# A change to a kernel

A Trainium2 kernel in raw Bass. Each change is traced through the code before it is run; then its result is given, and at the end why.

## The inputs

From the reference program:

~~~python
kernel_name = 'mk_lm_tower_d1_tok_ids2048_r4_52a10f'
~~~

The reference program's inputs, by name, type and shape:

~~~text
x: int32 [8, 256]
L0_tok_embed_low: float32 [50257, 64]
L0_tok_project_up: float32 [512, 64]
L0_attn_W_in: float32 [1536, 512]
L0_attn_b_in: float32 [1536]
L0_attn_W_out: float32 [512, 512]
L0_attn_b_out: float32 [512]
L0_ffn_gate_cp: float32 [8134]
L0_ffn_up_cp: float32 [8134]
L0_ffn_down_cp: float32 [8134]
~~~

## The kernel

This version passes the check below. Parts that the changes do not touch are left out, as marked.

~~~python
# ... lines 1 to 6 stand in the diff
F32 = mybir.dt.float32
F32R = mybir.dt.float32r
U32 = mybir.dt.uint32
U8 = mybir.dt.uint8
ALU = mybir.AluOpType
ACT = mybir.ActivationFunctionType
AX = mybir.AxisListType
P = 128
HID = 512
INTER = 2048
BATCH, SEQ = 8, 256
TOKENS = BATCH * SEQ
RANK = 64
HEADS, HEAD_DIM = 16, 32
EPS = 1e-5
SCALE = float(HEAD_DIM) ** -0.5
MASKED = -1e30
BLOCK_TILES = 4
BLOCK = BLOCK_TILES * P
STEPS = TOKENS // BLOCK
TILES = TOKENS // P
KT = HID // P
MT = INTER // P
BLOCK_SEQS = BLOCK // SEQ
SEQ_TILES = SEQ // P
QUAD = P // HEAD_DIM
GROUPS_A = KT * BLOCK_SEQS
N_WEIGHTS = HID * INTER
N_CTRL = max(16, int(N_WEIGHTS / 128.9))
DEG = 4
# ... lines 37 to 42 left out
FEAT = 32
STACK = 3 * FEAT
U_SCALE = 64.0
GM = MT // GROUPS
# ... lines 47 to 69 left out
def _tables():
    interval, step = _grid()
    rows = interval.reshape(INTER, HID)
    first = rows[:, 0]
    ends = np.array([[np.searchsorted(r, r[0] + 1 + c) for c in range(WINDOWS)] for r in rows])
# ... lines 75 to 78 left out
    group = [[] for _ in range(GROUPS)]
# ... lines 80 to 88 left out
    spare = where >= HID
    where = np.where(spare, (where - HID + 1) * PITCH - 1, where)
    psi = np.zeros((4, INTER, SEGS, DEG))
    phi = np.zeros((5, INTER, WINDOWS))
    for n, i in enumerate(order):
# ... lines 94 to 97 left out
        for c in range(WINDOWS):
            h = start[g, c] + WIN
            if h < HID and rows[i, h] == first[i] + c:
# ... lines 101 to 104 left out
    for g in range(GROUPS):
        for t in range(KT):
            for r in range(P):
                h = where[t, r]
                if t == g and not spare[t, r]:
# ... lines 110 to 118 left out
    for g in range(GROUPS):
        for r in range(P):
            if spare[g, r]:
# ... lines 122 to 126 left out
            n = slice(g * INTER // GROUPS, (g + 1) * INTER // GROUPS)
            side[r, n] = rows[order[n], h] - first[order[n]] - c
# ... lines 129 to 135 left out
    low = np.floor(np.arange(INTER) * step).astype(np.int64)
    kind = low[tile].reshape(GROUPS, GM, P)
    d_starts = [min(int(kind[:, r].min()), D_SEGS - D_WIDE) for r in range(GM)]
    assert all(kind[:, r].max() + 1 < d_starts[r] + D_WIDE for r in range(GM))
    for m in range(MT):
        for r in range(P):
            i = tile[m, r]
            for x in range(2):
                k = low[i] + x
                at = DEG * (k - d_starts[m % GM])
                d_eval[at:at + DEG, m, x, r] = ((i - PITCH * k) / D_SCALE) ** np.arange(DEG)
            d_side[r, m] = interval.reshape(HID, INTER)[:, i] - d_first - low[i]
# ... lines 148 to 152 left out
    f32 = {
        "c_psi": by_partition(psi, 1), "c_phi": by_partition(phi, 1), "c_dpsi": by_partition(d_psi, 1),
        "c_mask": np.tile(causal, (1, QUAD)), "c_ident": np.eye(P),
# ... lines 156 to 162 left out
def _windows(points, starts, width, tiles):
    padded = np.concatenate([points[:1], points, np.repeat(points[-1:], D_WIN)])
    rows = np.stack([padded[s:s + width] for s in starts])
    return np.ascontiguousarray(rows.reshape(tiles, P, width).transpose(1, 0, 2).reshape(P, -1))
def build(nc, a, out, d_starts):
    with ExitStack() as top:
        banks = top.enter_context(nc.psum_tensor("banks", [P, 8, 512], F32))
        bank = [banks[:, n, :] for n in range(8)]
# ... lines 171 to 176 left out
        with ExitStack() as ctx:
            attention(nc, a, ctx, sems, banks, bank, h_all, ident, splines, norm2)
        with ExitStack() as ctx:
            ffn(nc, a, out, ctx, sems, bank, h_all, ident, splines, norm2)
# ... lines 181 to 187 left out
def apart(engine, tick):
    engine.sem_inc(tick, 1)
def attention(nc, a, ctx, sems, banks, bank, h_all, ident, splines, norm2):
    def sb(name, shape, dt=F32, where=ctx):
        return where.enter_context(nc.sbuf_tensor(name, shape, dt))
# ... lines 193 to 204 left out
    bias_qk = sb("bias_qk", [P, 2 * KT])
    bias_v = sb("bias_v", [P, KT])
    bias_out = sb("bias_out", [P, HID])
    mask = sb("mask", [P, QUAD * P], F32R)
# ... lines 209 to 211 left out
    with ExitStack() as prep:
# ... lines 213 to 215 left out
        mask_f = sb("mask_f", [P, QUAD * P], where=prep)
        parts = [(up_f[:, :], up_hi[:, :])] + [(win_f[:, k, :], win_hi[:, k, :]) for k in range(KT)] \
# ... lines 218 to 223 left out
        def _(sp):
# ... lines 225 to 234 left out
            sp.dma_start(bias_qk[:, :], a["b_qk"]).then_inc(const_in, 16)
# ... lines 236 to 239 left out
        def _(pool):
            pool.wait_ge(tok_in, 16)
            for n in range(TILES):
                pool.indirect_dma_start(
                    out=low_all[:, n, :], out_offset=None, in_=a["embed"],
# ... lines 245 to 247 left out
        def _(act):
            for n, (src, hi) in enumerate(parts):
                act.wait_ge(loaded, 16 * (2 + 2 * KT))
                act.activation(hi, src, ACT.Copy).then_inc(split_hi, 1)
# ... lines 252 to 255 left out
        def _(dve):
            for n, (src, hi, lo) in enumerate(rests):
                dve.wait_ge(split_hi, n + 1)
                dve.tensor_tensor(lo, src, hi.bitcast(F32), ALU.subtract).then_inc(split_lo, 1)
# ... lines 260 to 262 left out
    q_hi = sb("q_hi", [P, 2, BLOCK], F32R)
    q_lo = sb("q_lo", [P, 2, BLOCK], F32R)
    k_hi = sb("k_hi", [P, BLOCK_TILES, QUAD, P], F32R)
    k_lo = sb("k_lo", [P, BLOCK_TILES, QUAD, P], F32R)
    v = sb("v", [P, BLOCK_TILES, HID])
    p = sb("p", [P, 2, 3, QUAD, P])
# ... lines 269 to 271 left out
    row_max = sb("row_max", [P, 2, 2, QUAD])
    neg_max = sb("neg_max", [P, 2, 2, QUAD])
    sums = sb("sums", [P, 2, 2, QUAD])
    recips = sb("recips", [P, 2, 2, QUAD])
    stats = sb("stats", [P, BLOCK_TILES, 6])
    mean_var = sb("mean_var", [P, BLOCK_TILES, 2])
    var_eps = sb("var_eps", [P, BLOCK_TILES])
# ... lines 279 to 288 stand in the diff
    turn_bank = [bank[3], bank[4]]
# ... lines 290 to 303 stand in the diff
        pe.matmul(psum_out, hi_t, hi, start=first, stop=False)
# ... lines 305 to 315 stand in the diff
            pe.wait_ge(low2_ready, i + 1)
            for t in range(BLOCK_TILES):
                mm = pe.transpose(spare[:, t * P:(t + 1) * P], low2[:, t, :, :].rearrange("p a r -> p (a r)"),
                                  ident[:, :])
            mm.then_inc(low_mm, 1)
        def embed(i, t):
            if t == 0:
                pe.wait_ge(low_ready, i + 1)
            else:
                pe.wait_ge(h_copied, i * BLOCK_TILES + t)
            tk = slice(t * P, (t + 1) * P)
            pe.matmul(spare[:, :], low_t[:, tk], up_hi[:, :], start=True, stop=False)
            pe.matmul(spare[:, :], low_t[0:RANK, tk], up_lo[:, :], start=False, stop=True).then_inc(h_mm, 1)
        def turn_tokens(i, k):
            if k == 0:
                pe.wait_ge(x_ready, i * BLOCK_TILES + BLOCK_TILES)
            elif not first_step(i):
                pe.wait_ge(xt_done, i * KT + k)
            for t in range(BLOCK_TILES):
# ... lines 335 to 361 stand in the diff
                o = score_banks[:, n, :]
                tq = slice(sq * SEQ + q * P, sq * SEQ + (q + 1) * P)
                if q == k:
                    pe.matmul(o, ident_r[:, :], mask[:, :], start=True, stop=False)
                tk = sq * SEQ_TILES + k
                mm = split3(pe, o, q_hi[:, m % 2, tq], q_lo[:, m % 2, tq],
                            k_hi[:, tk, :, :].rearrange("p h k -> p (h k)"),
                            k_lo[:, tk, :, :].rearrange("p h k -> p (h k)"), q != k, True)
                if n != 1:
                    mm.then_inc(sc_mm, 1)
        def turn(i, g):
            pe.wait_ge(p_normal, i * GROUPS_A + g + 1)
            for n in range(3):
# ... lines 375 to 377 left out
                for hd in range(QUAD):
                    mm = pe.transpose(turn_bank[c % 2][:, hd * P:(hd + 1) * P], p[:, g % 2, n, hd, :], ident[:, :])
                mm.then_inc(pt_mm, 1)
        def values(i, g):
            m, sq = divmod(g, BLOCK_SEQS)
            cols = slice(m * P, (m + 1) * P)
            pe.wait_ge(pt_done, i * 3 * GROUPS_A + 3 * g + 3)
# ... lines 385 to 391 stand in the diff
            mm.then_inc(pv_mm, 1)
        def project_out(i, t):
            if t == 0:
                pe.wait_ge(p_ready, i * GROUPS_A + GROUPS_A)
            if t % SEQ_TILES == 0:
                pe.wait_ge(at_done, i * GROUPS_A + GROUPS_A - BLOCK_SEQS + t // SEQ_TILES + 1)
            tk = slice(t * P, (t + 1) * P)
            for k in range(KT):
                mm = split3(pe, out_bank[t][:, :], at_hi[:, k, tk], at_lo[:, k, tk],
                            wout_hi[:, k, :], wout_lo[:, k, :], k == 0, k == KT - 1)
# ... lines 402 to 446 stand in the diff
                pe.wait_ge(out_done, i * BLOCK_TILES + 2)
                scores(nxt, 0)
            project_out(i, 2)
            project_out(i, 3)
        low_turn(0)
        for t in range(BLOCK_TILES):
# ... lines 453 to 467 stand in the diff
    def _(act):
        def low(i):
            act.wait_ge(low_mm, i + 1)
            act.activation(low_t[:, :], spare[:, :], ACT.Copy).then_inc(low_hi, 1)
        def embedded(i, t):
            act.wait_ge(h_mm, i * BLOCK_TILES + t + 1)
            act.activation(x[:, t, :], spare[:, :], ACT.Copy).then_inc(h_copied, 1)
# ... lines 475 to 491 stand in the diff
                for q in range(SEQ_TILES):
                    blocks = slice(q, 2 * q + 1)
                    e = act.activation(p[:, g % 2, blocks, hd, :], score_banks[:, blocks, hd * P:(hd + 1) * P],
                                       ACT.Exp, bias=neg_max[:, g % 2, q, hd:hd + 1], scale=SCALE,
                                       accum_out=sums[:, g % 2, q, hd:hd + 1])
            e.then_inc(p_ready, 1)
        def attended(i, g):
            m, sq = divmod(g, BLOCK_SEQS)
            act.wait_ge(pv_mm, i * GROUPS_A + g + 1)
            for r in range(QUAD):
                rows = slice(r * HEAD_DIM, (r + 1) * HEAD_DIM)
                act.activation(by_tile(at_hi[rows, m, sq * SEQ:(sq + 1) * SEQ]), o_banks[rows, :, r * P:(r + 1) * P],
# ... lines 504 to 530 stand in the diff
        for t in range(BLOCK_TILES):
# ... lines 532 to 539 stand in the diff
        step(STEPS - 1, False)
# ... lines 541 to 548 stand in the diff
        def inverse_deviation(i):
            pool.wait_ge(stat_ready, i + 1)
            apart(pool, pool_tick)
            pool.tensor_scalar(var_eps[:, :], mean_var[:, :, 1], EPS, None, ALU.add).then_inc(pool_a, 1)
            pool.wait_ge(pool_a, i + 1)
            pool.tensor_tensor(rstd[:, :], var_eps[:, :], minus_half[:, :], ALU.pow).then_inc(rstd_ready, 1)
        def step(i, more):
            for g in range(GROUPS_A):
                pool.wait_ge(recip_ready, i * GROUPS_A + g + 1)
                for n in range(3):
                    part = p[:, g % 2, n, :, :]
                    ins = pool.tensor_tensor(part, part, recips[:, g % 2, min(n, 1), :].unsqueeze(2)
# ... lines 561 to 573 stand in the diff
            step(i, True)
        step(STEPS - 1, False)
        splines.coefficients(pool)
        norm2.rstd_of(pool, 0)
    @block.vector
    def _(dve):
        def look_up(i):
            dve.tensor_copy(low2[:, :, :, :], low_all[:, bass.ds(i * BLOCK_TILES, BLOCK_TILES), :].unsqueeze(2)
                            .broadcast_to([P, BLOCK_TILES, 2, RANK])).then_inc(low2_ready, 1)
        def low(i):
# ... lines 584 to 593 stand in the diff
                st = dve.bn_aggr(mean_var[:, t, :], stats[:, t, :])
            st.then_inc(stat_ready, 1)
        def normalise(i):
            dve.wait_ge(rstd_ready, i + 1)
            for t in range(BLOCK_TILES):
                dve.wait_ge(h_kept, i * BLOCK_TILES + t + 1)
                dve.tensor_scalar(x[:, t, :], x[:, t, :], mean_var[:, t, 0:1], rstd[:, t:t + 1], ALU.subtract,
                                  ALU.mult).then_inc(x_ready, 1)
        def tokens_lo(i, k):
# ... lines 603 to 628 stand in the diff
                src = score_banks[:, q:2 * q + 1, :].rearrange("p b (h k) -> p h b k", h=QUAD)
                dve.tensor_reduce(row_max[:, g % 2, q, :], src, AX.XY, ALU.max).then_inc(max_read, 1)
            dve.wait_ge(max_read, i * 2 * GROUPS_A + 2 * g + 2)
            dve.tensor_scalar(neg_max[:, g % 2, :, :], row_max[:, g % 2, :, :], -SCALE, None,
                              ALU.mult).then_inc(max_ready, 1)
        def over_sums(i, g):
            dve.wait_ge(p_ready, i * GROUPS_A + g + 1)
            dve.reciprocal(recips[:, g % 2, :, :], sums[:, g % 2, :, :]).then_inc(recip_ready, 1)
        def turned(i, g):
            for n in range(3):
                c = 3 * g + n
                dve.wait_ge(pt_mm, i * 3 * GROUPS_A + c + 1)
                dve.tensor_copy(pt[:, g % 2, n, :], turn_bank[c % 2][:, :]).then_inc(pt_done, 1)
        def attended(i, g):
            m, sq = divmod(g, BLOCK_SEQS)
            for r in range(QUAD):
                rows = slice(r * HEAD_DIM, (r + 1) * HEAD_DIM)
                own = slice(sq * SEQ, (sq + 1) * SEQ)
                dve.wait_ge(at_hi_done, (i * GROUPS_A + g) * QUAD + r + 1)
                ins = dve.scalar_tensor_tensor(
                    out=by_tile(at_lo[rows, m, own]), in0=o_banks[rows, :, r * P:(r + 1) * P],
                    scalar=bias_v[rows, m:m + 1], in1=by_tile(at_hi[rows, m, own]).bitcast(F32),
                    op0=ALU.add, op1=ALU.subtract)
            ins.then_inc(at_done, 1)
        def add_out(i, t):
            dve.wait_ge(out_mm, i * BLOCK_TILES + t + 1)
            row = h_all[:, bass.ds(i * BLOCK_TILES + t, 1), :].rearrange("p a n -> p (a n)")
            dve.tensor_tensor(row, out_bank[t][:, :], row, ALU.add).then_inc(out_done, 1)
        def step(i, more):
# ... lines 658 to 696 stand in the diff
                maxima(nxt, 0)
            add_out(i, 2)
            add_out(i, 3)
# ... lines 700 to 711 stand in the diff
            step(i, True)
        step(STEPS - 1, False)
    @block.sync
    def _(sp):
        sp.wait_ge(proj_done, STEPS * JOBS)
# ... lines 717 to 722 left out
def flat(t):
    names = " ".join("abcd"[:len(t.shape) - 1])
    return t[(slice(None),) * len(t.shape)].rearrange(f"p {names} -> p ({names})")
def weighted(engine, link, term, dst, points_of, table_of, taps, shape):
    t = term[:, 0:int(np.prod(shape))].rearrange("p (a b c) -> p a b c", a=shape[0], b=shape[1])
    link(engine.tensor_tensor(dst, points_of(0), table_of(0), ALU.mult))
# ... lines 729 to 734 stand in the diff
    stats = sb("stats2", [P, BLOCK_TILES, 6])
    mean_var = sb("mean_var2", [P, BLOCK_TILES, 2])
    var_eps = sb("var_eps2", [P, BLOCK_TILES])
    minus_half = sb("minus_half2", [P, BLOCK_TILES])
    rstd = sb("rstd2", [P, BLOCK_TILES])
    stat_ready, rstd_ready, x_ready, dve_a, pool_a, dve_tick, pool_tick = sems(
        "stat_ready2", "rstd_ready2", "x_ready2", "dve_a2", "pool_a2", "dve_tick2", "pool_tick2")
    def h_row(i, t):
        return h_all[:, bass.ds(i * BLOCK_TILES + t, 1), :].rearrange("p a n -> p (a n)")
    def moments_of(dve, i):
        for t in range(BLOCK_TILES):
            dve.bn_stats(stats[:, t, :], h_row(i, t)).then_inc(dve_a, 1)
        for t in range(BLOCK_TILES):
            dve.wait_ge(dve_a, i * BLOCK_TILES + t + 1)
            apart(dve, dve_tick)
            ins = dve.bn_aggr(mean_var[:, t, :], stats[:, t, :])
        ins.then_inc(stat_ready, 1)
    def normalise(dve, i, x):
# ... lines 753 to 755 left out
        for t in range(BLOCK_TILES):
            row = h_row(i, t)
# ... lines 758 to 767 left out
            for dst, src in pieces:
                ins = dve.tensor_scalar(dst, src, mean_var[:, t, 0:1], rstd[:, t:t + 1], ALU.subtract, ALU.mult)
            ins.then_inc(x_ready, 1)
    def rstd_of(pool, i):
        if first_step(i):
            pool.memset(minus_half[:, :], -0.5)
        pool.wait_ge(stat_ready, i + 1)
        apart(pool, pool_tick)
# ... lines 776 to 782 stand in the diff
        self.size = 0
        with ExitStack() as ctx:
            def sb(name, shape, dt=F32):
                self.size += 4 * int(np.prod(shape[1:]))
                return ctx.enter_context(nc.sbuf_tensor(name, shape, dt))
            def twice(name, shape):
                loaded = raw(nc, name + "_in", shape)
                return loaded, sb(name, shape, F32R)
            self.d_side = sb("d_side", [P, MT, HID // 4], U32)
            self.psi = sb("psi", [P, 4, MT, SEGS, DEG])
            self.phi = sb("phi", [P, 5, MT, WINDOWS])
            self.points = {w: sb(f"{w}_points", [P, MT, G_WIN]) for w in NAMES}
            self.d_eval_in, self.d_eval = twice("d_eval", [STACK, MT, 2, P])
            self.d_psi = sb("d_psi", [P, 4, KT, D_SEGS, DEG])
            assert 4 * 4 * INTER <= self.size
            self.d_points = sb("d_points", [P, KT, D_WIN])
            self.d_coef = sb("d_coef", [P, KT, D_SEGS * DEG])
            self.term = sb("term", [P, MT * MOM])
            self.coef = {w: sb(f"{w}_coef", [P, MT, FEAT]) for w in NAMES}
            assert 4 * (4 * INTER + BLOCK_TILES * HID) <= self.size
            self.evaluate_in, self.evaluate = twice("evaluate", [STACK, GROUPS, 2, P])
            self.side = sb("side", [P, INTER // 4], U32)
            self.d_thrice = sb("d_thrice", [P, GM, KT, 3, FEAT])
            self.d_stack = sb("d_stack", [STACK, GM, HID], F32R)
        self.a, self.d_starts = a, d_starts
        self.table_in, self.eval_in, self.matrices_ready, self.d_coef_done, self.d_laid_out, self.coef_done, self.link = sems(
            "table_in", "eval_in", "matrices_ready", "d_coef_done", "d_laid_out", "coef_done", "gen_a")
# ... lines 810 to 819 left out
    def as_parts(self, act):
        act.wait_ge(self.eval_in, 16 * 4)
        for src, dst in ((self.evaluate_in, self.evaluate), (self.d_eval_in, self.d_eval)):
            act.activation(flat(dst), flat(src), ACT.Copy).then_inc(self.matrices_ready, 1)
        act.wait_ge(self.d_coef_done, 1)
        for r, first in enumerate(self.d_starts):
            act.activation(self.d_thrice[:, r, :, :, :], self.d_coef[:, :, DEG * first:DEG * first + FEAT]
                           .unsqueeze(2).broadcast_to([P, KT, 3, FEAT]), ACT.Copy).then_inc(self.d_laid_out, 1)
    def coefficients(self, pool):
# ... lines 829 to 833 left out
        pool.sem_inc(self.d_coef_done, 1)
# ... lines 835 to 842 left out
        pool.sem_inc(self.coef_done, 1)
def ffn(nc, a, out, ctx, sems, bank, h_all, ident, splines, norm2):
    def sb(name, shape, dt=F32, where=ctx):
        return where.enter_context(nc.sbuf_tensor(name, shape, dt))
# ... lines 847 to 861 left out
    (xt_mm, xt_hi_done, xt_done, feat_mm, feat_hi, feat_done, gu_mm, silu_done, prod_done, act_hi_done, act_done,
# ... lines 863 to 865 left out
    h_row, x_ready = norm2.h_row, norm2.x_ready
    LN_AT, BASIS_AT = 9, 14
    with ExitStack() as gen:
# ... lines 869 to 875 left out
        for w in NAMES:
            for g in range(GROUPS):
                n = slice(g * INTER // GROUPS, (g + 1) * INTER // GROUPS)
# ... lines 879 to 881 left out
        def schedule(turn, job):
            for t in range(GM):
                turn(t)
            for j in range(len(jobs)):
                if j % 2 == 0 and GM + j // 2 < len(turns):
                    turn(GM + j // 2)
                job(j)
        def rest_done(j):
            return (lo_vector, j // 3 + 1) if j % 3 == 2 else (lo_pool, j + 1 - (j + 1) // 3)
        def rest(engine, j):
            engine.wait_ge(hi_done, j + 1)
            engine.tensor_tensor(jobs[j][5], w_f[:, j % W_BUFS, :], jobs[j][4].bitcast(F32),
                                 ALU.subtract).then_inc(rest_done(j)[0], 1)
        block = gen.enter_context(nc.Block())
        @block.sync
        def _(sp):
# ... lines 898 to 900 left out
        def _(pe):
            def turn(t):
# ... lines 903 to 908 left out
                for n, rows in enumerate(turns[t][0]):
                    mm = pe.transpose(bank[t % 2][0:STACK, n * P:(n + 1) * P],
                                      rows.rearrange("p c f -> p (c f)"), ident[:, :])
                mm.then_inc(turn_mm, 1)
            def job(j):
                t, coefs, matrices = jobs[j][0:3]
                pe.wait_ge(far_lo, t + 1)
                if j >= 3:
                    pe.wait_ge(picked, j - 2)
                for x in range(2):
                    mm = pe.matmul(bank[2 + 2 * (j % 3) + x][:, :], matrices[:, x, :], coefs, start=True, stop=True)
                mm.then_inc(evaluated, 1)
            pe.wait_ge(splines.matrices_ready, 2)
            schedule(turn, job)
        @block.scalar
        def _(act):
            def turn(t):
                act.wait_ge(turn_mm, t + 1)
                act.activation(turns[t][1], bank[t % 2][0:STACK, :], ACT.Copy).then_inc(far_hi, 1)
# ... lines 928 to 932 left out
            def job(j):
                act.wait_ge(evaluated, j + 1)
                if j >= W_BUFS:
                    act.wait_ge(*rest_done(j - W_BUFS))
                act.activation(w_f[:, j % W_BUFS, :], bank[2 + 2 * (j % 3)][:, :], ACT.Copy).then_inc(copied, 1)
                if j > 0:
                    copy_hi(j - 1)
                if j == LN_AT - 2:
                    act.wait_ge(turn_mm, GM + GROUPS)
                    lay_out("up")
# ... lines 943 to 946 left out
            schedule(turn, job)
            copy_hi(len(jobs) - 1)
        @block.vector
        def _(dve):
            def turn(t):
                low = slice(2 * FEAT, STACK)
                dve.wait_ge(far_hi, t + 1)
                dve.tensor_tensor(turns[t][1][low, :], bank[t % 2][low, :], turns[t][1][low, :].bitcast(F32),
                                  ALU.subtract).then_inc(far_lo, 1)
            def job(j):
                dve.wait_ge(copied, j + 1)
                dve.copy_predicated(w_f[:, j % W_BUFS, :], jobs[j][3],
                                    bank[3 + 2 * (j % 3)][:, :]).then_inc(picked, 1)
                if j > 0 and (j - 1) % 3 == 2:
                    rest(dve, j - 1)
                if j == LN_AT:
                    dve.wait_ge(laid_out, len(NAMES))
                    norm2.normalise(dve, 0, x)
                if j == BASIS_AT:
                    dve.wait_ge(basis_in, 32)
                    for src, dst in ((basis_hi_in, basis_hi), (basis_lo_in, basis_lo)):
                        dve.tensor_copy(flat(dst), flat(src))
            dve.wait_ge(splines.eval_in, 16 * 4)
            schedule(turn, job)
            rest(dve, len(jobs) - 1)
        @block.gpsimd
        def _(pool):
# ... lines 974 to 979 left out
    acc = bank[0:4]
    front = bank[4:8]
    block = ctx.enter_context(nc.Block())
    @block.tensor
    def _(pe):
        def turn(i, g):
            for t in range(BLOCK_TILES):
                mm = pe.transpose(front[g][:, t * P:(t + 1) * P], x[:, t, g * P:(g + 1) * P], ident[:, :])
            mm.then_inc(xt_mm, 1)
        def step(i, more):
            pe.wait_ge(xt_done, i * KT + KT)
            for g in range(GROUPS):
                for k in range(KT):
                    for n, (w, y) in enumerate(((basis_hi, xt_hi), (basis_hi, xt_lo), (basis_lo, xt_hi))):
# ... lines 994 to 996 left out
            def gate_up(m):
# ... lines 998 to 1004 left out
                cols = slice(m * P, (m + 1) * P)
                for n, w in enumerate(NAMES):
                    o = front[2 * (m % 2) + n][:, :]
                    pe.matmul(o, near_hi[w][:, cols], xt_hi[:, g, :], start=True, stop=False)
                    pe.matmul(o, near_lo[w][:, cols], xt_hi[:, g, :], start=False, stop=False)
                    pe.matmul(o, near_hi[w][:, cols], xt_lo[:, g, :], start=False, stop=False)
                    mm = pe.matmul(o, far[w][:, cols], feat[:, g, :], start=False, stop=True)
                mm.then_inc(gu_mm, 1)
            def down(m):
                pe.wait_ge(act_done, i * MT + m + 1)
                for t in range(BLOCK_TILES):
                    tk = slice(t * P, (t + 1) * P)
# ... lines 1017 to 1019 left out
                    pe.matmul(acc[t][:, :], act_hi[:, m % 2, tk], down_hi[:, m, :], start=first, stop=False)
                    pe.matmul(acc[t][:, :], act_lo[:, m % 2, tk], down_hi[:, m, :], start=False, stop=False)
                    mm = pe.matmul(acc[t][:, :], act_hi[:, m % 2, tk], down_lo[:, m, :], start=False, stop=last)
                mm.then_inc(down_mm, 1)
            for m in range(MT + 2):
                if m < MT:
                    gate_up(m)
                elif more:
                    n = m - MT
                    if n == 0:
                        pe.wait_ge(x_ready, (i + 1) * BLOCK_TILES + BLOCK_TILES)
# ... lines 1031 to 1035 left out
        pe.wait_ge(x_ready, BLOCK_TILES)
# ... lines 1037 to 1043 left out
    def _(act):
        def turned(i, g):
            act.wait_ge(xt_mm, i * KT + g + 1)
            act.activation(xt_hi[:, g, :], front[g][:, :], ACT.Copy).then_inc(xt_hi_done, 1)
# ... lines 1048 to 1074 left out
    def _(pool):
        with pool.Fori(1, STEPS) as i:
            norm2.rstd_of(pool, i)
    @block.vector
    def _(dve):
        def turned(i, g):
            dve.wait_ge(xt_hi_done, i * KT + g + 1)
            dve.tensor_tensor(xt_lo[:, g, :], front[g][:, :], xt_hi[:, g, :].bitcast(F32),
                              ALU.subtract).then_inc(xt_done, 1)
        def step(i, more):
            for g in range(GROUPS):
                mid = slice(FEAT, 2 * FEAT)
                dve.wait_ge(feat_hi, i * GROUPS + g + 1)
                dve.tensor_tensor(feat[mid, g, :], front[g][mid, :], feat[mid, g, :].bitcast(F32),
                                  ALU.subtract).then_inc(feat_done, 1)
            def split_lo(m):
                dve.wait_ge(act_hi_done, i * MT + m + 1)
                dve.tensor_tensor(act_lo[:, m % 2, :], act_f[:, m % 2, :], act_hi[:, m % 2, :].bitcast(F32),
                                  ALU.subtract).then_inc(act_done, 1)
            for m in range(MT):
# ... lines 1095 to 1099 left out
                if more and m == MT // 2:
                    norm2.moments_of(dve, i + 1)
                if more and m == MT // 2 + 3:
                    norm2.normalise(dve, i + 1, x)
# ... lines 1104 to 1108 left out
            for t in range(BLOCK_TILES):
                dve.tensor_tensor(h_row(i, t), acc[t][:, :], h_row(i, t), ALU.add).then_inc(out_ready, 1)
# ... lines 1111 to 1117 left out
    def _(sp):
        rows = out.rearrange("b s d -> (b s) d")
        with sp.Fori(0, STEPS) as i:
            for t in range(BLOCK_TILES):
                sp.wait_ge(out_ready, i * BLOCK_TILES + t + 1)
                sp.dma_start(rows[bass.ds(i * BLOCK + t * P, P), :], h_row(i, t)).then_inc(stored, 16)
        sp.wait_ge(stored, 16 * TILES)
def kernel(x, L0_tok_embed_low, L0_tok_project_up, L0_attn_W_in, L0_attn_b_in, L0_attn_W_out, L0_attn_b_out,
           L0_ffn_gate_cp, L0_ffn_up_cp, L0_ffn_down_cp):
    import concourse.bacc as bacc
# ... lines 1128 to 1149 left out
~~~

## The check

Each version is built for the chip and then run in the instruction-level simulator with its race detector on. The run must end, and the outputs must be finite and agree with the reference within bounds. A version can fail by a data race, a semaphore race, a deadlock, NaN or inf, wrong values, a read of memory that it has not written, or a refusal by the build. The simulator fills memory that was never written with NaN and refuses most reads of bytes that still belong to an earlier tile.

## Change 1, to the kernel above

~~~diff
--- before.py
+++ after.py
@@ -1,6 +1,5 @@
 from contextlib import ExitStack
 from math import comb
-from types import SimpleNamespace
 import numpy as np
 import concourse.bass as bass
 from concourse import mybir
@@ -279,10 +278,10 @@
     minus_half = sb("minus_half", [P, BLOCK_TILES])
     rstd = sb("rstd", [P, BLOCK_TILES])
     (low2_ready, low_mm, low_hi, low_ready, h_mm, h_copied, h_kept, stat_ready, rstd_ready, x_ready, xt_mm, xt_hi_done,
-     xt_done, proj_mm, proj_hi, proj_done, sc_mm, max_read, max_ready, p_ready, recip_ready, p_normal, pt_mm,
+     xt_done, proj_mm, proj_hi, proj_done, k_ready, sc_mm, max_read, max_ready, p_ready, recip_ready, p_normal, pt_mm,
      pt_done, pv_mm, at_hi_done, at_done, out_mm, out_done, keys_clear, dve_a, pool_a, dve_tick, pool_tick) = sems(
         "low2_ready", "low_mm", "low_hi", "low_ready", "h_mm", "h_copied", "h_kept", "stat_ready", "rstd_ready",
-        "x_ready", "xt_mm", "xt_hi_done", "xt_done", "proj_mm", "proj_hi", "proj_done", "sc_mm", "max_read",
+        "x_ready", "xt_mm", "xt_hi_done", "xt_done", "proj_mm", "proj_hi", "proj_done", "k_ready", "sc_mm", "max_read",
         "max_ready", "p_ready", "recip_ready", "p_normal", "pt_mm", "pt_done", "pv_mm", "at_hi_done",
         "at_done", "out_mm", "out_done", "keys_clear", "dve_a", "pool_a", "dve_tick", "pool_tick")
     score_banks = banks[:, 0:3, :]
@@ -290,14 +289,13 @@
     o_banks = banks[:, 5:7, :]
     spare = bank[7]
     out_bank = [bank[0], bank[1], bank[3], bank[4]]
-    FIRST_JOBS = BLOCK_TILES + 2
-    JOBS = BLOCK_TILES + 2 * KT
+    ORDER = (("q", 0, bank[7]), ("k", 0, bank[7]), ("v", 0, bank[5]), ("v", 1, bank[6]), ("q", 1, bank[7]),
+             ("k", 1, bank[7]), ("v", 2, bank[5]), ("v", 3, bank[6]), ("q", 2, bank[7]), ("k", 2, bank[7]),
+             ("q", 3, bank[7]), ("k", 3, bank[7]))
+    JOBS = len(ORDER)
+    PLACE = {(what, n): j for j, (what, n, _) in enumerate(ORDER)}
+    WITH_GROUP = [PLACE[("q", 1)], PLACE[("k", 1)], PLACE[("q", 2)], PLACE[("k", 2)], PLACE[("q", 3)], PLACE[("k", 3)]]
     BLOCKS = ((0, 0), (1, 0), (1, 1))
-    def job(j):
-        if 2 <= j < FIRST_JOBS:
-            return j - 2, None, None, bank[(7, 5, 6, 5)[j - 2]]
-        m, is_k = divmod(j if j < 2 else j - BLOCK_TILES, 2)
-        return None, m, is_k, spare
     def xt_bank(i, k):
         return bank[k] if first_step(i) else spare
     def split3(pe, psum_out, hi_t, lo_t, hi, lo, first, last):
@@ -305,11 +303,9 @@
         pe.matmul(psum_out, lo_t, hi, start=False, stop=False)
         return pe.matmul(psum_out, hi_t, lo, start=False, stop=last)
     block = ctx.enter_context(nc.Block())
-    HIS = KT * (1 + QUAD)
+    HIS = KT * (1 + 2 * QUAD)
     LN_AT = 4
     XT_AT = 6
-    def copies(m, is_k):
-        return m * (1 + QUAD) + 1 + is_k * QUAD
     @block.tensor
     def _(pe):
         def low_turn(i):
@@ -335,27 +331,29 @@
                 mm = pe.transpose(xt_bank(i, k)[:, t * P:(t + 1) * P], x[:, t, k * P:(k + 1) * P], ident[:, :])
             mm.then_inc(xt_mm, 1)
         def project(i, j):
-            t, m, is_k, o = job(j)
+            what, m, o = ORDER[j]
             if j == 0:
                 pe.wait_ge(xt_done, i * KT + KT)
-            if j == 1 or j >= FIRST_JOBS:
-                pe.wait_ge(proj_done, i * JOBS + j)
-            if j == 5:
-                pe.wait_ge(proj_done, i * JOBS + 4)
             for k in range(KT):
-                if t is not None:
-                    tk, cols = slice(t * P, (t + 1) * P), slice(2 * HID, 3 * HID)
+                if what == "v":
+                    tk, cols = slice(m * P, (m + 1) * P), slice(2 * HID, 3 * HID)
                     mm = split3(pe, o[:, :], xt_hi[:, k, tk], xt_lo[:, k, tk],
                                 win_hi[:, k, cols], win_lo[:, k, cols], k == 0, k == KT - 1)
                 else:
-                    cols = slice(is_k * HID + m * P, is_k * HID + (m + 1) * P)
+                    at = (what == "k") * HID + m * P
+                    cols = slice(at, at + P)
                     mm = split3(pe, o[:, :], win_hi[:, k, cols], win_lo[:, k, cols],
                                 xt_hi[:, k, :], xt_lo[:, k, :], k == 0, k == KT - 1)
             mm.then_inc(proj_mm, 1)
+        def tile_read(i, what, n):
+            pe.wait_ge(proj_done, i * JOBS + PLACE[(what, n)] + 1)
         def scores(i, g):
             m, sq = divmod(g, BLOCK_SEQS)
             if sq == 0:
-                pe.wait_ge(proj_done, i * JOBS + (FIRST_JOBS + 2 * m if m else 2))
+                tile_read(i, "q", m)
+                pe.wait_ge(k_ready, i * KT + m + 1)
+            else:
+                tile_read(i, "k", m)
             if g > 0:
                 pe.wait_ge(p_ready, i * GROUPS_A + g)
             for n, (q, k) in enumerate(BLOCKS):
@@ -385,7 +383,7 @@
             if g > 0:
                 pe.wait_ge(at_done, i * GROUPS_A + g)
             else:
-                pe.wait_ge(proj_done, i * JOBS + FIRST_JOBS)
+                tile_read(i, "v", BLOCK_TILES - 1)
             for n, (q, k) in enumerate(BLOCKS):
                 mm = pe.matmul(o_banks[:, q, :], v[:, sq * SEQ_TILES + k, cols], pt[:, g % 2, n, :],
                                start=k == 0, stop=q == k)
@@ -402,45 +400,57 @@
             mm.then_inc(out_mm, 1)
         def step(i, more):
             nxt = i + 1
-            for j in range(2, FIRST_JOBS):
-                project(i, j)
             for g in range(GROUPS_A):
-                if g > 0:
+                if g == 0:
+                    project(i, PLACE[("v", 0)])
+                    if more:
+                        tile_read(i, "k", 0)
+                        low_turn(nxt)
+                    project(i, PLACE[("v", 1)])
+                    if more:
+                        pe.wait_ge(low_ready, nxt + 1)
+                    else:
+                        tile_read(i, "k", 0)
+                    project(i, PLACE[("q", 1)])
+                else:
                     scores(i, g)
-                if g < JOBS - FIRST_JOBS:
-                    if more and g == 1:
-                        pe.wait_ge(low_ready, nxt + 1)
-                    if more and 2 <= g <= 4:
-                        pe.wait_ge(h_copied, nxt * BLOCK_TILES + (1, 3, 4)[g - 2])
-                    project(i, FIRST_JOBS + g)
+                    if g < len(WITH_GROUP):
+                        before = ORDER[WITH_GROUP[g] - (3 if g == 2 else 1)]
+                        tile_read(i, before[0], before[1])
+                        if more and g % 2 == 1:
+                            pe.wait_ge(h_copied, nxt * BLOCK_TILES + (1, 3, 4)[g // 2])
+                        project(i, WITH_GROUP[g])
                 if g == 1 and not first_step(i):
                     pe.wait_ge(out_done, i * BLOCK_TILES)
                 if g >= 1:
                     turn(i, g - 1)
-                if more and g == 2:
-                    pe.wait_ge(proj_done, i * JOBS + FIRST_JOBS + g + 1)
-                    embed(nxt, 1)
+                if g == 1:
+                    tile_read(i, "v", 1)
+                    project(i, PLACE[("v", 2)])
+                    project(i, PLACE[("v", 3)])
+                if more and g in (2, 4):
+                    tile_read(i, "q", 1 + g // 2)
+                    embed(nxt, 1 if g == 2 else 3)
                 if more and g >= XT_AT:
                     if g == XT_AT:
-                        pe.wait_ge(proj_done, i * JOBS + JOBS)
+                        tile_read(i, "k", KT - 1)
                     turn_tokens(nxt, 2 * (g - XT_AT))
                 if g >= 2:
                     values(i, g - 2)
-                if more and g in (0, 1, 3):
-                    pe.wait_ge(proj_done, i * JOBS + FIRST_JOBS + g + 1)
-                if more and g == 0:
-                    low_turn(nxt)
-                if more and 1 <= g <= 3:
-                    embed(nxt, (0, 2, 3)[g - 1])
+                if more and g in (0, 2):
+                    if g == 0:
+                        tile_read(i, "q", 1)
+                    embed(nxt, g)
                 if more and g >= XT_AT:
                     turn_tokens(nxt, 2 * (g - XT_AT) + 1)
-            if more:
-                project(nxt, 0)
             values(i, GROUPS_A - 2)
             if more:
-                project(nxt, 1)
+                project(nxt, PLACE[("q", 0)])
             turn(i, GROUPS_A - 1)
             project_out(i, 0)
+            if more:
+                tile_read(nxt, "q", 0)
+                project(nxt, PLACE[("k", 0)])
             project_out(i, 1)
             values(i, GROUPS_A - 1)
             if more:
@@ -453,15 +463,18 @@
             embed(0, t)
         for k in range(KT):
             turn_tokens(0, k)
-        project(0, 0)
-        project(0, 1)
+        project(0, PLACE[("q", 0)])
+        tile_read(0, "q", 0)
+        project(0, PLACE[("k", 0)])
         scores(0, 0)
         step(0, True)
         with pe.Fori(1, STEPS - 1) as i:
             step(i, True)
         step(STEPS - 1, False)
-    def head_keys(t, r):
-        return t[r * HEAD_DIM:(r + 1) * HEAD_DIM, :, r, :]
+    def head_keys(t, r, sq):
+        return t[r * HEAD_DIM:(r + 1) * HEAD_DIM, sq * SEQ_TILES:(sq + 1) * SEQ_TILES, r, :]
+    def copies(m, sq, r):
+        return m * (1 + 2 * QUAD) + 1 + sq * QUAD + r + 1
     def by_tile(ap):
         return ap.rearrange("p (t k) -> p t k", k=P)
     @block.scalar
@@ -475,17 +488,20 @@
         def tokens_hi(i, k):
             act.wait_ge(xt_mm, i * KT + k + 1)
             act.activation(xt_hi[:, k, :], xt_bank(i, k)[:, :], ACT.Copy).then_inc(xt_hi_done, 1)
-        def projected(i, j):
-            _, m, is_k, src = job(j)
+        def queries(i, m):
+            j = PLACE[("q", m)]
             act.wait_ge(proj_mm, i * JOBS + j + 1)
-            b = bias_qk[:, is_k * KT + m:is_k * KT + m + 1]
-            if not is_k:
-                act.activation(q_hi[:, m % 2, :], src[:, :], ACT.Identity, bias=b).then_inc(proj_hi, 1)
-            else:
-                for r in range(QUAD):
-                    rows = slice(r * HEAD_DIM, (r + 1) * HEAD_DIM)
-                    act.activation(head_keys(k_hi, r), by_tile(src[rows, :]), ACT.Identity,
-                                   bias=b[rows, :]).then_inc(proj_hi, 1)
+            act.activation(q_hi[:, m % 2, :], ORDER[j][2][:, :], ACT.Identity,
+                           bias=bias_qk[:, m:m + 1]).then_inc(proj_hi, 1)
+        def keys(i, m, sq):
+            j = PLACE[("k", m)]
+            act.wait_ge(proj_mm, i * JOBS + j + 1)
+            if sq > 0:
+                act.wait_ge(k_ready, i * KT + m + 1)
+            for r in range(QUAD):
+                rows = slice(r * HEAD_DIM, (r + 1) * HEAD_DIM)
+                act.activation(head_keys(k_hi, r, sq), by_tile(ORDER[j][2][rows, sq * SEQ:(sq + 1) * SEQ]),
+                               ACT.Identity, bias=bias_qk[rows, KT + m:KT + m + 1]).then_inc(proj_hi, 1)
         def exponentials(i, g):
             act.wait_ge(max_ready, i * GROUPS_A + g + 1)
             for hd in range(QUAD):
@@ -504,27 +520,32 @@
                                ACT.Identity, bias=bias_v[rows, m:m + 1]).then_inc(at_hi_done, 1)
         def step(i, more):
             nxt = i + 1
+            if more:
+                low(nxt)
             for g in range(GROUPS_A):
                 exponentials(i, g)
-                if g < JOBS - FIRST_JOBS:
-                    projected(i, FIRST_JOBS + g)
-                if more and g == 2:
-                    embedded(nxt, 1)
+                if g < len(WITH_GROUP):
+                    if g % 2 == 0:
+                        queries(i, 1 + g // 2)
+                    else:
+                        keys(i, 1 + g // 2, 0)
+                if more and g in (2, 4):
+                    embedded(nxt, 1 if g == 2 else 3)
                 if more and g >= XT_AT:
                     tokens_hi(nxt, 2 * (g - XT_AT))
                 if g >= 2:
                     attended(i, g - 2)
-                if more and g == 0:
-                    low(nxt)
-                if more and 1 <= g <= 3:
-                    embedded(nxt, (0, 2, 3)[g - 1])
+                if g < len(WITH_GROUP) and g % 2 == 1:
+                    keys(i, 1 + g // 2, 1)
+                if more and g in (0, 2):
+                    embedded(nxt, g)
                 if more and g >= XT_AT:
                     tokens_hi(nxt, 2 * (g - XT_AT) + 1)
-            if more:
-                projected(nxt, 0)
             attended(i, GROUPS_A - 2)
             if more:
-                projected(nxt, 1)
+                queries(nxt, 0)
+                keys(nxt, 0, 0)
+                keys(nxt, 0, 1)
             attended(i, GROUPS_A - 1)
         act.wait_ge(keys_clear, 2)
         low(0)
@@ -532,8 +553,9 @@
             embedded(0, t)
         for k in range(KT):
             tokens_hi(0, k)
-        projected(0, 0)
-        projected(0, 1)
+        queries(0, 0)
+        keys(0, 0, 0)
+        keys(0, 0, 1)
         step(0, True)
         with act.Fori(1, STEPS - 1) as i:
             step(i, True)
@@ -541,8 +563,8 @@
         splines.as_parts(act)
     @block.gpsimd
     def _(pool):
-        def keep(i):
-            for t in range(BLOCK_TILES):
+        def keep(i, tiles):
+            for t in tiles:
                 pool.wait_ge(h_copied, i * BLOCK_TILES + t + 1)
                 pool.tensor_tensor(h_all[:, bass.ds(i * BLOCK_TILES + t, 1), :].rearrange("p a n -> p (a n)"),
                                    x[:, t, :], bias_out[:, :], ALU.add).then_inc(h_kept, 1)
@@ -561,13 +583,14 @@
                                              .broadcast_to([P, QUAD, P]), ALU.mult)
                 ins.then_inc(p_normal, 1)
                 if more and g == LN_AT - 1:
-                    keep(i + 1)
+                    keep(i + 1, range(BLOCK_TILES - 1))
                 if more and g == LN_AT:
                     inverse_deviation(i + 1)
+                    keep(i + 1, range(BLOCK_TILES - 1, BLOCK_TILES))
         pool.memset(minus_half[:, :], -0.5)
         pool.memset(k_hi[:, :, :, :].rearrange("p a b c -> p (a b c)").bitcast(F32), 0.0).then_inc(keys_clear, 1)
         pool.memset(k_lo[:, :, :, :].rearrange("p a b c -> p (a b c)").bitcast(F32), 0.0).then_inc(keys_clear, 1)
-        keep(0)
+        keep(0, range(BLOCK_TILES))
         inverse_deviation(0)
         step(0, True)
         with pool.Fori(1, STEPS - 1) as i:
@@ -584,10 +607,10 @@
             dve.wait_ge(low_hi, i + 1)
             dve.tensor_tensor(low_t[RANK:, :], spare[RANK:, :], low_t[RANK:, :].bitcast(F32),
                               ALU.subtract).then_inc(low_ready, 1)
+        def moment_of(i, t):
+            dve.wait_ge(h_copied, i * BLOCK_TILES + t + 1)
+            dve.bn_stats(stats[:, t, :], x[:, t, :]).then_inc(dve_a, 1)
         def moments_of(i):
-            for t in range(BLOCK_TILES):
-                dve.wait_ge(h_copied, i * BLOCK_TILES + t + 1)
-                dve.bn_stats(stats[:, t, :], x[:, t, :]).then_inc(dve_a, 1)
             for t in range(BLOCK_TILES):
                 dve.wait_ge(dve_a, i * BLOCK_TILES + t + 1)
                 apart(dve, dve_tick)
@@ -603,26 +626,24 @@
             dve.wait_ge(xt_hi_done, i * KT + k + 1)
             dve.tensor_tensor(xt_lo[:, k, :], xt_bank(i, k)[:, :], xt_hi[:, k, :].bitcast(F32),
                               ALU.subtract).then_inc(xt_done, 1)
-        def projected(i, j):
-            t, m, is_k, src = job(j)
-            if t is not None:
-                dve.wait_ge(proj_mm, i * JOBS + j + 1)
-                dve.tensor_copy(v[:, t, :], src[:, :]).then_inc(proj_done, 1)
-                return
-            b = bias_qk[:, is_k * KT + m:is_k * KT + m + 1]
-            if not is_k:
-                dve.wait_ge(proj_hi, i * HIS + copies(m, is_k))
-                dve.scalar_tensor_tensor(out=q_lo[:, m % 2, :], in0=src[:, :], scalar=b,
-                                         in1=q_hi[:, m % 2, :].bitcast(F32), op0=ALU.add,
-                                         op1=ALU.subtract).then_inc(proj_done, 1)
-            else:
-                for r in range(QUAD):
-                    rows = slice(r * HEAD_DIM, (r + 1) * HEAD_DIM)
-                    dve.wait_ge(proj_hi, i * HIS + copies(m, is_k) - QUAD + r + 1)
-                    ins = dve.scalar_tensor_tensor(
-                        out=head_keys(k_lo, r), in0=by_tile(src[rows, :]), scalar=b[rows, :],
-                        in1=head_keys(k_hi, r).bitcast(F32), op0=ALU.add, op1=ALU.subtract)
-                ins.then_inc(proj_done, 1)
+        def v_tile(i, t):
+            j = PLACE[("v", t)]
+            dve.wait_ge(proj_mm, i * JOBS + j + 1)
+            dve.tensor_copy(v[:, t, :], ORDER[j][2][:, :]).then_inc(proj_done, 1)
+        def queries(i, m):
+            dve.wait_ge(proj_hi, i * HIS + m * (1 + 2 * QUAD) + 1)
+            dve.scalar_tensor_tensor(out=q_lo[:, m % 2, :], in0=ORDER[PLACE[("q", m)]][2][:, :],
+                                     scalar=bias_qk[:, m:m + 1], in1=q_hi[:, m % 2, :].bitcast(F32), op0=ALU.add,
+                                     op1=ALU.subtract).then_inc(proj_done, 1)
+        def keys(i, m, sq):
+            for r in range(QUAD):
+                rows = slice(r * HEAD_DIM, (r + 1) * HEAD_DIM)
+                dve.wait_ge(proj_hi, i * HIS + copies(m, sq, r))
+                ins = dve.scalar_tensor_tensor(
+                    out=head_keys(k_lo, r, sq), in0=by_tile(ORDER[PLACE[("k", m)]][2][rows, sq * SEQ:(sq + 1) * SEQ]),
+                    scalar=bias_qk[rows, KT + m:KT + m + 1], in1=head_keys(k_hi, r, sq).bitcast(F32), op0=ALU.add,
+                    op1=ALU.subtract)
+            ins.then_inc(k_ready if sq == 0 else proj_done, 1)
         def maxima(i, g):
             for q in range(SEQ_TILES):
                 dve.wait_ge(sc_mm, i * 2 * GROUPS_A + 2 * g + q + 1)
@@ -658,39 +679,47 @@
             nxt = i + 1
             if more:
                 look_up(nxt)
-            for j in range(2, FIRST_JOBS):
-                projected(i, j)
-                if j == 2:
-                    over_sums(i, 0)
+            v_tile(i, 0)
+            if more:
+                low(nxt)
+            v_tile(i, 1)
             for g in range(GROUPS_A):
                 if g > 0:
                     maxima(i, g)
                     turned(i, g - 1)
+                if g < len(WITH_GROUP):
+                    if g % 2 == 0:
+                        queries(i, 1 + g // 2)
+                    else:
+                        keys(i, 1 + g // 2, 0)
+                if more and g >= XT_AT:
+                    tokens_lo(nxt, 2 * (g - XT_AT))
+                over_sums(i, g)
+                if g >= 2:
+                    attended(i, g - 2)
+                if g < len(WITH_GROUP) and g % 2 == 1:
+                    keys(i, 1 + g // 2, 1)
+                if g == 1:
+                    v_tile(i, 2)
+                    v_tile(i, 3)
+                if more and 1 <= g <= LN_AT:
+                    moment_of(nxt, g - 1)
                 if more and g == LN_AT:
                     moments_of(nxt)
-                if g < JOBS - FIRST_JOBS:
-                    projected(i, FIRST_JOBS + g)
-                if more and g >= XT_AT:
-                    tokens_lo(nxt, 2 * (g - XT_AT))
-                if g > 0:
-                    over_sums(i, g)
-                if g >= 2:
-                    attended(i, g - 2)
-                if more and g == 0:
-                    low(nxt)
                 if more and g == LN_AT + 1:
                     normalise(nxt)
                 if more and g >= XT_AT:
                     tokens_lo(nxt, 2 * (g - XT_AT) + 1)
-            if more:
-                projected(nxt, 0)
             attended(i, GROUPS_A - 2)
             if more:
-                projected(nxt, 1)
+                queries(nxt, 0)
             turned(i, GROUPS_A - 1)
             if not more:
                 norm2.moments_of(dve, 0)
             add_out(i, 0)
+            if more:
+                keys(nxt, 0, 0)
+                keys(nxt, 0, 1)
             add_out(i, 1)
             attended(i, GROUPS_A - 1)
             if more:
@@ -700,12 +729,15 @@
         dve.wait_ge(keys_clear, 2)
         look_up(0)
         low(0)
+        for t in range(BLOCK_TILES):
+            moment_of(0, t)
         moments_of(0)
         normalise(0)
         for k in range(KT):
             tokens_lo(0, k)
-        projected(0, 0)
-        projected(0, 1)
+        queries(0, 0)
+        keys(0, 0, 0)
+        keys(0, 0, 1)
         maxima(0, 0)
         step(0, True)
         with dve.Fori(1, STEPS - 1) as i:
@@ -729,6 +761,9 @@
     for m in range(1, taps):
         link(engine.tensor_tensor(t, points_of(m), table_of(m), ALU.mult))
         link(engine.tensor_tensor(dst, dst, t, ALU.add))
+class Parts:
+    def __init__(self, **parts):
+        self.__dict__.update(parts)
 def second_norm(nc, ctx, sems, h_all):
     def sb(name, shape):
         return ctx.enter_context(nc.sbuf_tensor(name, shape, F32))
@@ -776,7 +811,7 @@
         pool.tensor_scalar(var_eps[:, :], mean_var[:, :, 1], EPS, None, ALU.add).then_inc(pool_a, 1)
         pool.wait_ge(pool_a, i + 1)
         pool.tensor_tensor(rstd[:, :], var_eps[:, :], minus_half[:, :], ALU.pow).then_inc(rstd_ready, 1)
-    return SimpleNamespace(h_row=h_row, moments_of=moments_of, normalise=normalise, rstd_of=rstd_of, x_ready=x_ready)
+    return Parts(h_row=h_row, moments_of=moments_of, normalise=normalise, rstd_of=rstd_of, x_ready=x_ready)
 NAMES = ("gate", "up")
 class Splines:
     def __init__(self, nc, a, sems, d_starts):
~~~

### Trace

1. Hunks in order.
- `SimpleNamespace` gives way to class `Parts`; new semaphore `k_ready`.
- `ORDER`, `PLACE`, `WITH_GROUP` replace `job`: places q0=0, k0=1, v0=2, v1=3, q1=4, k1=5, v2=6, v3=7, q2=8, k2=9, q3=10, k3=11; q and k in bank 7, v in banks 5 and 6. `JOBS`=12 as before (4+8). `HIS`=36.
- PE: `project` loses its `proj_done` waits; new `tile_read`; `scores` waits on `k_ready`; `step` reordered.
- ACT: `queries`, `keys` per sequence; `low` moved ahead of the loop; `embedded` at g=0,2,2,4.
- Pool: `keep` split into tiles 0..2 and tile 3.
- DVE: `moment_of`, `v_tile`, `queries`, `keys`; `step` reordered.

2. Counts. DVE increments `proj_done` in the order q0, k0 (sq 1), v0, v1, q1 (g0), k1 (g1), v2, v3, q2, k2, q3, k3: this is `ORDER`. PE projects v0, v1, q1, k1, v2, v3, q2 (g2), k2, q3, k3, then next q0, k0, so `proj_mm` agrees. `proj_hi` per m: 1+4+4=9; `copies(0,0,0)`=2, `copies(3,1,3)`=27+1+4+4=36=`HIS`. `k_ready` rises once per m, and `i * KT + m + 1` matches. `Parts` sets the same five attributes.

3. Bank 7, PE writers in turn.
- `low_turn(nxt)` follows `tile_read(i, "k", 0)`.
- q1 follows `low_ready` nxt+1, which follows `low_hi`.
- `embed(nxt, 0)` follows `tile_read` q1 and `low_ready`.
- k1 (g1): before = ORDER[4] = q1, and `h_copied` nxt*4+1.
- q2 (g2): ORDER[8-3] = k1.
- `embed(nxt, 1)`: `tile_read` q2; embed 2 waits `h_copied` nxt*4+2.
- k2 (g3): q2 and nxt*4+3. q3 (g4): k2. Embed 3: q3. k3 (g5): q3 and nxt*4+4.
- `turn_tokens` at g6: k3, then `xt_done`. Next q0: `xt_done` nxt*4+4. Next k0: `tile_read(nxt, "q", 0)`.
In the last step the `tile_read` calls before the remaining projections stay. Every writer has its reader's signal.

4. ACT against DVE in bank 7 during keys. DVE `keys(m, 0)` reads quadrant r after ACT's copy r, while ACT is on r+1. The Trainium skill, "PSUM — Partial Sum Buffer", states that different quadrants of one bank run clean and the same quadrant collides even at disjoint columns. Could ACT's sq 1 copy meet DVE's sq 0 read? `act.wait_ge(k_ready, i * KT + m + 1)` holds it back. The increment rides the last of DVE's four instructions.

5. Banks 5 and 6 (`o_banks`). v0 of step i+1 follows `scores(nxt, 0)`, but does it follow DVE `attended(i, 7)`? `project_out(i, 2)` waits `at_done` i*8+8-2+1+1 = i*8+8, all eight groups, before the next step. v2, v3 follow `tile_read(i, "v", 1)`, value 4, covering v0 and v1. `values(i, 0)` waits for v3. The SBUF `v` tiles are rewritten after `proj_mm` of later matmuls than `values(i, 7)`; the Trainium skill, "TensorE: Matmul & The Clock Gate", has matmuls ending in program order.

6. `k_hi`, `k_lo`, `q_hi`. ACT `keys(m, 0)` at g=2m-1 writes tiles 0,1, last read by `scores(2m-2)`. `keys(m, 1)` writes tiles 2,3, read by `scores(2m-1)`, issued before `project` of k_m, whose `proj_mm` ACT awaits. `scores` with sq 0 waits q_m and `k_ready`; sq 1 waits `tile_read` k_m. Off-diagonal parts keep the Pool memset zeros. No gap in these three.

7. Cycles at g0, g1. DVE v0 needs PE v0; DVE `low` needs ACT `low`, which needs `low_turn`, which needs k0 and `low2_ready`, both earlier on DVE. ACT `exponentials(i,0)` then `queries(1)`; PE reaches q1 after `low_ready`. At g1 PE `turn(0)` needs `p_normal` 1, from `over_sums(0)`, which DVE issues at g0 after `queries(1)`. PE `scores(2)` needs `k_ready` and `p_ready` 2, both from g1. `values(0)` needs v3, copied at the end of DVE g1. All resolve.

8. Tail. PE: `values(6)`, q0', `turn(7)`, `project_out(0)`, k0', `project_out(1)`, `values(7)`. DVE: `attended(6)`, `queries`, `turned(7)`, `add_out(0)`, keys, `add_out(1)`, `attended(7)`. ACT: `attended(6)`, `queries`, keys 0, keys 1, `attended(7)`. `project_out(0)` needs `at_done` i*8+7, given by `attended(6)`. `out_bank[0]`, `[1]` are free after `p_ready` i*8+8. ACT's `k_ready` wait is met by DVE after `add_out(0)`, which needs only `project_out(0)`. `xt_hi` rewrites at g6 come after k3's matmuls. The waits in `turn` are left out (375 to 377).

9. Layer norm chain. DVE `moment_of(nxt, g-1)` at g=1..4 waits `h_copied` 1..4; tile 3 is embedded at PE g4 after DVE `queries(3)`, earlier in the same trip. `moments_of` follows at g4 with `dve_a` waits. Pool g3: `keep` tiles 0..2 need `h_copied` up to 3 (g2). Pool g4: `inverse_deviation` needs `stat_ready`; DVE issues `over_sums(4)` first, and `moments_of` needs nothing from Pool g4. `normalise` at g5 waits `h_kept` 4, given at Pool g4. DVE `turned(4)` at g5 needs `p_normal` 5, incremented before `inverse_deviation`. No cycle.

10. `x` rewritten earlier: `embedded(nxt, 0)` at ACT g0 follows `h_mm`, later than the previous transposes of `x`. `low_t` is rewritten after `low_mm`, later than the previous embeds. `low2`: `look_up(nxt)` has no wait; its previous reader `low_turn(i)` finished before `low_hi`, which DVE awaited in `low(i)`.

11. Can a wait be met by different increments? `sc_mm`, `proj_done`, `proj_hi`, `k_ready` each have one incrementing engine, in fixed order. `h_kept` still counts t=0..3.

12. Pool `p[:, g % 2]`. ACT `exponentials(g)` overwrites the slot read by `turn(g-2)`. It waits `max_ready` g+1, after `scores(g)`, issued after `turn(g-2)`. `sums` slot: `over_sums(g-2)` precedes `maxima(g)` on DVE, whose `max_ready` ACT awaits; the move of `over_sums(0)` into g0 keeps it ahead of `maxima(2)`. `recips` slot 0 for g0 of step i+1: Pool read it for group 6, and DVE `turned(i, 6)` awaited `pt_mm` behind `p_normal` 7.

13. First step prologue. With `xt_bank` = banks 0..3, `scores(0,0)` writes banks 0..2 after q0, which waited `xt_done` 4. q0 writes bank 7 after embed 3, read by ACT before `x_ready`. k0 follows the added `tile_read(0, "q", 0)`. `stats` rewritten at g1 of step 0: the earlier `bn_aggr` reads lie behind `rstd_ready`, awaited in `normalise`. `out_done` i*4 at g1 still precedes `turn(0)` into banks 3, 4.

14. New operands. `head_keys` gives [32, 2, 128]; `by_tile` of 256 columns gives [32, 2, 128]. One PSUM input per DVE instruction; scalar and `in1` start on the same `rows`. No new SBUF buffer; one semaphore is added.

15. Weighing. The counts agree, each bank 7 and bank 5/6 write is preceded by its reader's signal, and no wait cycle turned up in prologue, middle or last step. The riskiest new access is ACT's second read of bank 7 in `keys(i, m, 1)` beside DVE's reads of the same quadrants; `act.wait_ge(k_ready, i * KT + m + 1)` closes it. The forecast is a pass.

Verdict before the run: it passes the check (chance of passing: 82 in 100).

### Result

The version passed the check.

## Why change 1 passed

A near version failed with a data race:

~~~text
PsumBankConflict: PSUM bank conflict (core 0): DVE READ(banks) and the earlier Activation READ(banks) both use PSUM bank 7, partitions 0-31, and nothing orders them: the earlier instruction is Activation instruction #26 and engine DVE is only synchronized with Activation instructions through #22.
Prior Instruction I-1916 : ACT Activation wait:S[proj_mm]>=2 out=[dt.float32r@k_hi_set+1024:[[2048, 32], [512, 2], [1, 128]]] in=[dt.float32@banks_set+3840:[[4096, 32], [1, 256]], dt.float32@bias_qk_set+4:[[8, 32], [1, 1]], 1, 0] func=ActivationFunctionType.Identity  update:S[proj_hi]++1
[cut]
~~~

From that version to this one:

~~~diff
--- before.py
+++ after.py
@@ -352,5 +352,7 @@
             if sq == 0:
                 tile_read(i, "q", m)
-            pe.wait_ge(k_ready, (i * KT + m) * BLOCK_SEQS + sq + 1)
+                pe.wait_ge(k_ready, i * KT + m + 1)
+            else:
+                tile_read(i, "k", m)
             if g > 0:
                 pe.wait_ge(p_ready, i * GROUPS_A + g)
@@ -495,4 +497,6 @@
             j = PLACE[("k", m)]
             act.wait_ge(proj_mm, i * JOBS + j + 1)
+            if sq > 0:
+                act.wait_ge(k_ready, i * KT + m + 1)
             for r in range(QUAD):
                 rows = slice(r * HEAD_DIM, (r + 1) * HEAD_DIM)
@@ -640,7 +644,5 @@
                     scalar=bias_qk[rows, KT + m:KT + m + 1], in1=head_keys(k_hi, r, sq).bitcast(F32), op0=ALU.add,
                     op1=ALU.subtract)
-            ins.then_inc(k_ready, 1)
-            if sq == BLOCK_SEQS - 1:
-                dve.sem_inc(proj_done, 1)
+            ins.then_inc(k_ready if sq == 0 else proj_done, 1)
         def maxima(i, g):
             for q in range(SEQ_TILES):
~~~

The change splits the key copy per sequence, so ACT reads each quadrant of bank 7 twice while DVE reads it too. The rule is in the Trainium skill, "PSUM — Partial Sum Buffer": two engines on one bank × quadrant collide, read against read and at disjoint columns included; the message applies the same rule.

The message names I-1916, waiting on `proj_mm`>=2 (k0), writing `k_hi_set+1024` (tile 2 at 512 elements a tile) and reading `banks_set+3840` = 7×512+256 on partitions 0-31: ACT's `keys(0, 0, 1)`, r=0. The DVE side is cut; it is likely `keys(0, 0, 0)`, r=0. That read waits `proj_hi` 2, ACT's sq 0, r=0 copy, four instructions earlier, which fits #22 against #26. In the near version only `proj_mm` held ACT back, so it ran on into sq 1.

The added `act.wait_ge(k_ready, i * KT + m + 1)` under `if sq > 0` holds it until DVE's fourth sq 0 read completes. `ins.then_inc(k_ready if sq == 0 else proj_done, 1)` makes that count one per m. DVE's sq 1 reads still follow ACT's through `copies(m, sq, r)`. The chip was not run.

The trace in hindsight. Step 4 decided it: it asked whether ACT's sq 1 copy could meet DVE's sq 0 read in one quadrant of bank 7 and closed it with the `k_ready` wait, the line whose absence the near version's conflict points to. Step 15 named the same access. Step 8 rested on left-out lines, the waits in `turn`; step 7's "`queries(1)`" in ACT and step 9's Pool order rest on printed lines. The result settles that the unseen waits raise no race or deadlock in the simulator.

To carry over. When one PSUM evacuation is split by columns into passes shared by ACT and DVE, check that the first engine's later pass waits for the second engine's earlier reads of the same bank × quadrant; disjoint columns do not separate them.
